# A change to a kernel

A Trainium2 kernel in raw Bass. Each change is traced through the code before it is run; then its result is given, and at the end why.

## The inputs

The reference program's inputs, by name, type and shape:

~~~text
x: float32 [32, 56, 56, 128]
L0_conv_norm1_g: float32 [128]
L0_conv_norm1_b: float32 [128]
L0_conv_qkv_w: float32 [384, 128]
L0_conv_qkv_b: float32 [384]
L0_conv_rel_pos_table: float32 [169, 16]
L0_conv_proj_w: float32 [128, 128]
L0_conv_proj_b: float32 [128]
L0_conv_norm2_g: float32 [128]
L0_conv_norm2_b: float32 [128]
L0_conv_fc1_w: float32 [512, 128]
L0_conv_fc1_b: float32 [512]
L0_conv_fc2_w: float32 [128, 512]
L0_conv_fc2_b: float32 [128]
~~~

## The kernel

This version passes the check below. Parts that the changes do not touch are left out, as marked.

~~~python
from contextlib import ExitStack
import numpy as np
import concourse.bass as bass
from concourse import mybir
F32 = mybir.dt.float32
F16 = mybir.dt.float16
ALU = mybir.AluOpType
ACT = mybir.ActivationFunctionType
AX_X = mybir.AxisListType.X
B, H, W, C = 32, 56, 56, 128
WS, SS = 7, 3
NH = 16
HD = C // NH
HID = 4 * C
CH = HID // C
NW = W // WS
WT = WS * WS
BT = NW * WT
NU = NW // 2
TP = 2 * W
PAIRS_OF_IMAGES = B // 2
BANDS = H // WS
STEPS = BANDS * PAIRS_OF_IMAGES
EDGE = (BANDS - 1) * PAIRS_OF_IMAGES
HB = NH // 2
NG, NR = 4, 4
GQ, EQ = 4, 4
HP = 64
MAX_ROW = 3
MASK_ROWS = 2 * WT
BIAS_ROWS = MASK_ROWS + 8
KP = HP + WT
VC = 32
EPS = 1e-5
HALVES = ((0, 4), (4, 7))
FC2_PARTS = ((0, 3), (3, 7))
HT = WS * TP // 2
W_SCALE = 64.0
LOW_SCALE = 2048.0
def swin_block_kernel(nc, x, wqT, wkT, wvT, wvpT, wpT, w1T, w2T, cols, rows, table_k, table_q, ident, eye,
                      mxq_fixed, own_rows, parts, classes_k, classes_q, spread, out):
    xr = x.rearrange("b h w c -> (b h) w c")
    outr = out.rearrange("b h w c -> (b h) w c")
    ctx = ExitStack()
    def sb(name, shape, dt=F32):
        return ctx.enter_context(nc.sbuf_tensor(name, shape, dt))
    def sem(name):
        return ctx.enter_context(nc.semaphore(name))
    with ctx:
        w_p = sb("w_p", [C, C])
        wq_hi, wq_lo, wk_hi, wk_lo, wv_hi, wv_lo = (
            sb(n, [C, C], F16) for n in ("wq_hi", "wq_lo", "wk_hi", "wk_lo", "wv_hi", "wv_lo"))
        w1_hi, w1_lo = (sb(n, [C, HID], F16) for n in ("w1_hi", "w1_lo"))
        w_2 = sb("w_2", [C, CH, C])
        col = sb("col", [C, 7 + CH])
        G1, B1, G2, B2, BQ, BK, BV, BF = range(8)
# ... lines 57 to 59 left out
        eye_k = sb("eye_k", [C, 4, 2, HP], F16)
        own = sb("own", [C, 2])
        is_part = sb("is_part", [C, 2])
        bias = sb("bias", [C, 2, HB * WT], F16)
        scrap = sb("scrap", [1, 1])
        half = sb("half", [TP, WS])
        x_in = sb("x_in", [TP, WS, C])
        st1, st2 = sb("st1", [TP, WS, 6]), sb("st2", [TP, WS, 6])
        mv1, mv2 = sb("mv1", [TP, WS, 2]), sb("mv2", [TP, WS, 2])
        ve1, ve2 = sb("ve1", [TP, WS]), sb("ve2", [TP, WS])
        rs1, rs2 = sb("rs1", [TP, WS]), sb("rs2", [TP, WS])
        mr1, mr2 = sb("mr1", [TP, WS]), sb("mr2", [TP, WS])
        nm1, nm2 = sb("nm1", [TP, WS]), sb("nm2", [TP, WS])
        z1, z2 = x_in, sb("z2", [TP, WS, C])
        yT_hi, yT_lo = ([sb(f"{n}{e}", [C, NW, 2, HP], F16) for e in range(2)] for n in ("yT_hi", "yT_lo"))
        q_hi, q_lo, k_hi, k_lo = (sb(n, [C, NW, 2, WT], F16) for n in ("q_hi", "q_lo", "k_hi", "k_lo"))
        mx_q = [sb(f"mx_q{e}", [C, GQ, 2 * BT], F16) for e in range(2)]
        mx_k = sb("mx_k", [C, GQ, EQ, 2 * BT], F16)
        st_q = [sb(f"st_q{e}", [C, EQ, GQ, 2 * BT], F16) for e in range(2)]
        st_k = [sb(f"st_k{e}", [C, GQ, 2 * BT], F16) for e in range(2)]
        neg_max = sb("neg_max", [C, EQ, NG, NW])
        neg_maxT = sb("neg_maxT", [C, 2, WT], F16)
        v_own = sb("v_own", [C, NW, NH, VC])
# ... lines 83 to 94 left out
        hid = sb("hid", [C, CH, WS * TP])
        y_out = sb("y_out", [TP, WS, C])
        bias_k, bias_q = (hid[:, j, :].rearrange("p (h q) -> p h q", h=NH) for j in range(2))
        part_hi, part_lo = (hid[:, 2, :].bitcast(F16).rearrange("p (a c) -> p a c", a=2)[:, a] for a in range(2))
        w_1, bv_wide = hid[:, 3, 0:HID], hid[:, 3, HID:HID + TP]
        w_q, w_k, w_v, w_vp = (oT_raw[:, k // 3, (k % 3) * C:(k % 3 + 1) * C] for k in range(4))
        strips_k, strips_q = (nc.dram_tensor(n, [WS, NH, (2 * WS - 1) * WS], F32, kind="Internal").ap()
                              for n in ("strips_k", "strips_q"))
        ps = ctx.enter_context(nc.psum_tensor("ps", [C, 8, 512], F32))
        def tokens_of(bank):
            return ps[:, bank:bank + 2, :].rearrange("p b (i c) -> p (b i) c", c=C)
        maxT_ps = ps[:, 6, NG * 2 * WT:NG * 2 * WT + KP]
        bp_ps, sums_ps = ps[0:TP, 6, 0:C], ps[:, 7, 2 * C:4 * C]
        (s_w, s_const, s_x, s_st1, s_ln1, s_ve1, s_rs1, s_mr1, s_nm1, s_z1, s_t1, s_qk, s_hi, s_lo,
         s_v, s_vown, s_mx_dma, s_rows, s_max, s_maxT, s_negT, s_st_dma, s_neg_dma, s_st, s_exp, s_pv,
         s_pv_sb, s_o_dma, s_sum_dma, s_rsum, s_r_hi, s_r_rest, s_r_lo, s_rr_dma, s_spread, s_oT, s_proj,
         s_xres_dma, s_xres, s_x1, s_st2, s_ln2, s_ve2, s_rs2, s_mr2, s_nm2, s_z2, s_x1b, s_t2, s_h_hi,
         s_h_lo, s_fc1, s_gelu, s_fc2, s_fin, s_stored, s_bd1, s_bd2, s_zero, s_init, s_initp, s_inita, s_bt,
         s_bv, s_bp_mm, s_vown_b, s_y_hi, s_y_lo, s_w_split) = (
            sem(n) for n in (
                "weights_in", "constants_in", "x_loaded", "stats1_done", "moments1_done", "var_eps1_done",
                "rstd1_done", "mean_rstd1_done", "neg_mean1_done", "z1_ready", "z1_transposed",
                "qk_projected", "qk_high_ready", "qk_low_ready", "v_projected", "v_own_ready",
                "max_operands_in", "max_logits_ready", "max_taken", "max_transposed", "neg_maxT_ready",
                "core_operands_in", "neg_max_in", "logits_ready", "exp_done", "pv_done", "pv_copied",
                "o_in", "sums_in", "r_sums_ready", "r_high_ready", "r_rest_ready", "r_low_ready",
                "r_rows_in", "r_spread", "oT_ready", "projected", "x_res_loaded", "x_res_biased",
                "x1_ready", "stats2_done", "moments2_done", "var_eps2_done", "rstd2_done",
                "mean_rstd2_done", "neg_mean2_done", "z2_ready", "x1_biased", "z2_transposed",
                "h_high_ready", "h_low_ready", "fc1_done", "gelu_done", "fc2_done", "y_ready", "y_stored",
                "strips_out", "bias_in", "bias_cleared", "vector_set_up", "gpsimd_set_up", "scalar_set_up",
                "set_up_step", "v_bias_wide", "proj_bias_ready", "v_own_second_ready", "y_high_ready", "y_low_ready", "weights_split"))
        N_MX, N_ST, N_NEG, N_O, N_SUM, N_RR = (16 * k for k in (5, 15, 4, 2, 2, 2))
        def v_place(im, b):
            rows_ = slice(HP * im, HP * im + WT)
            return v_own[rows_, 4 * b:4 * b + 4, :, :].rearrange("p w h (d s) -> p w h d s", s=4)[:, :, :, :, im]
        def v_made(im, b):
            rows_ = slice(HP * im, HP * im + WT)
            return ps[rows_, 7 - b, :].rearrange("p (w h d) -> p w h d", w=4, h=NH)
        def exists(n):
            return 0 <= n < STEPS
        def past(n, k):
            return n > k
        def loads(n, edge):
            return 64 * (n + 1) - 32 * EDGE if edge else 32 * (n + 1)
        def band_dmas(eng, dram, tile, n, edge, store, signal):
            for im in range(2):
                if edge:
                    base = (n - EDGE) * (2 * H) + im * H
                    pieces = ((base + H - WS + SS, 0, WS - SS), (base, WS - SS, SS))
                else:
                    base = (n % PAIRS_OF_IMAGES) * (2 * H) + (n // PAIRS_OF_IMAGES) * WS + SS + im * H
                    pieces = ((base, 0, WS),)
                for row, i0, k in pieces:
                    d = dram[bass.ds(row, k), :, :].rearrange("r w c -> w r c")
                    s = tile[W * im:W * im + W, i0:i0 + k, :]
                    eng.dma_start(d if store else s, s if store else d).then_inc(signal, 16)
        def turns(body):
            for t in range(-2, STEPS + 3):
                body(t, lambda n: n >= EDGE, lambda k: (t + k) % 2)
        N_W, N_CONST = 10, 7
        block = ctx.enter_context(nc.Block())
        @block.sync
        def _(sp):
            band_dmas(sp, xr, x_in, 0, False, False, s_x)
            for strips, table in ((strips_k, table_k), (strips_q, table_q)):
                lines = table.rearrange("h (a b) -> (h a) b", b=2 * WS - 1)
                for j in range(WS):
                    sp.dma_start(strips[j].rearrange("h (a b) -> (h a) b", b=WS),
                                 lines[:, WS - 1 - j:2 * WS - 1 - j]).then_inc(s_bd1, 16)
            for dst, src in ((w_q, wqT), (w_k, wkT), (w_v, wvT), (w_vp, wvpT), (w_p, wpT), (w_1, w1T), (col, cols)):
                sp.dma_start(dst[:, :], src).then_inc(s_w, 16)
            sp.dma_start(w_2[:, :, :], w2T.rearrange("(a p) n -> p a n", p=C)).then_inc(s_w, 16)
            sp.dma_start(proj_b[:, :], rows[0:1, :].to_broadcast([TP, C])).then_inc(s_w, 16)
            sp.dma_start(fc2_b[:, :], rows[1:2, :].to_broadcast([TP, C])).then_inc(s_w, 16)
            sp.wait_ge(s_bd1, 16 * 2 * WS)
            sp.wait_ge(s_zero, 1)
            for i in range(WS):
                span = slice((WS - 1 - i) * WS, (WS - 1 - i) * WS + WT)
                for copy in range(2):
                    r = copy * WT + WS * i
                    sp.dma_start(bias_k[r:r + WS, :, :], strips_k[:, :, span]).then_inc(s_bd2, 16)
                r = 32 * (i // 3) + 1 + i % 3
                sp.dma_start(bias_q[r:r + 4 * WS:4, :, :], strips_q[:, :, span]).then_inc(s_bd2, 16)
            sp.dma_start(bias_k[MASK_ROWS:BIAS_ROWS, :, :], classes_q).then_inc(s_bd2, 16)
            r = 32 * (WS // 3) + 1 + WS % 3
            sp.dma_start(bias_q[r:r + 4 * 8:4, :, :], classes_k).then_inc(s_bd2, 16)
            def neg(n, heads, par):
                for e in heads:
                    row = 32 * e + MAX_ROW
                    sp.dma_start(st_q[par][row:row + 1, e, :, :].rearrange("p g c -> p (g c)"),
                                 neg_maxT[32 * e:32 * (e + 1), :, :]).then_inc(s_neg_dma, 16)
            def body(t, edge, odd):
# ... lines 188 to 218 left out
                    neg(n, (2, 3), odd(0))
                n = t + 1
                if exists(n):
                    if past(n, 0):
                        sp.wait_ge(s_rows, NW * n)
                    else:
                        sp.wait_ge(s_init, 2)
                        sp.wait_ge(s_initp, 1)
                    sp.wait_ge(s_hi, 2 * n + 1)
                    for e in range(EQ):
                        sp.dma_start(mx_k[32 * e:32 * (e + 1):4, :, e, :],
                                     k_hi[32 * e:32 * (e + 1), :, :, :].rearrange("c w m q -> c (w m q)")
                                     ).then_inc(s_mx_dma, 16)
                    sp.wait_ge(s_hi, 2 * n + 2)
# ... lines 233 to 235 left out
                if exists(n):
                    sp.wait_ge(s_fin, 2 * (n + 1))
                    band_dmas(sp, outr, y_out, n, edge(n), True, s_stored)
                n = t + 1
                if exists(n):
                    if past(n, 1):
                        sp.wait_ge(s_st, NW * (n - 1))
                    if past(n, 0):
                        sp.wait_ge(s_st_dma, N_ST * n)
                    sp.wait_ge(s_lo, 2 * (n + 1))
                    for term, (qq, kk) in enumerate(((q_hi, k_hi), (q_hi, k_lo), (q_lo, k_hi))):
                        sp.dma_start(st_k[odd(1)][term:C:4, :, :],
                                     kk[:, :, :, :].rearrange("c w m q -> c (w m q)")).then_inc(s_st_dma, 16)
                        for e in range(EQ):
                            sp.dma_start(st_q[odd(1)][32 * e + term:32 * (e + 1):4, e, :, :],
                                         qq[32 * e:32 * (e + 1), :, :, :].rearrange("c w m q -> c (w m q)")
# ... lines 252 to 257 left out
            turns(body)
            sp.wait_ge(s_stored, loads(STEPS - 1, True))
        @block.gpsimd
        def _(pool):
            for dst, src in ((idn, ident), (own, own_rows), (is_part, parts), (sel, spread)):
                pool.dma_start(dst[:, :], src).then_inc(s_const, 16)
            pool.dma_start(eye_k[:, :, :, :], eye).then_inc(s_const, 16)
            for e in range(2):
                pool.dma_start(mx_q[e][:, :, :], mxq_fixed[e]).then_inc(s_const, 16)
            nc.gpsimd.memset(half[:, :], -0.5)
            for e in range(2):
                nc.gpsimd.memset(st_q[e][:, :, :, :], 0.0)
                nc.gpsimd.memset(yT_hi[e][:, :, :, :], 0.0)
                nc.gpsimd.memset(yT_lo[e][:, :, :, :], 0.0)
                last = nc.gpsimd.memset(st_k[e][:, :, :], 1.0)
            last.then_inc(s_initp, 1)
            def norm(n, s_mom, mv, ve, s_ve, rs, s_rs, mr, s_mr, nm, s_nm, src, z, s_free, s_z):
                pool.wait_ge(s_mom, n + 1)
                nc.gpsimd.tensor_scalar(ve[:, :], mv[:, :, 1], 1.0, EPS, ALU.mult, ALU.add).then_inc(s_ve, 1)
                pool.wait_ge(s_ve, n + 1)
                nc.gpsimd.tensor_tensor(rs[:, :], ve[:, :], half[:, :], ALU.pow).then_inc(s_rs, 1)
                pool.wait_ge(s_rs, n + 1)
                nc.gpsimd.tensor_tensor(mr[:, :], mv[:, :, 0], rs[:, :], ALU.mult).then_inc(s_mr, 1)
                pool.wait_ge(s_mr, n + 1)
                nc.gpsimd.tensor_scalar(nm[:, :], mr[:, :], -1.0, 0.0, ALU.mult, ALU.add).then_inc(s_nm, 1)
                pool.wait_ge(s_nm, n + 1)
                if past(n, 0):
                    pool.wait_ge(s_free, n)
                for i in range(WS):
                    last = nc.gpsimd.tensor_scalar(z[:, i, :], src[:, i, :], rs[:, i:i + 1], nm[:, i:i + 1],
                                                   ALU.mult, ALU.add)
                last.then_inc(s_z, 1)
            def body(t, edge, odd):
                n = t - 1
                if exists(n):
# ... lines 293 to 295 left out
                    nc.gpsimd.tensor_scalar(r_hi[:, :, :], sums[:, :, :], 1.0, 0.0,
                                            ALU.mult, ALU.add).then_inc(s_r_hi, 1)
                    pool.wait_ge(s_r_hi, n + 1)
                    nc.gpsimd.tensor_tensor(sums[:, :, :], sums[:, :, :], r_hi[:, :, :],
                                            ALU.subtract).then_inc(s_r_rest, 1)
                    pool.wait_ge(s_r_rest, n + 1)
                    nc.gpsimd.tensor_scalar(r_lo[:, :, :], sums[:, :, :], LOW_SCALE, 0.0,
                                            ALU.mult, ALU.add).then_inc(s_r_lo, 1)
                    if n == 0:
                        pool.wait_ge(s_w, 16 * N_W)
                        pool.wait_ge(s_init, 2)
                    pool.wait_ge(s_xres_dma, loads(n, edge(n)))
                    nc.gpsimd.tensor_tensor(x_res[:, :, :], x_res[:, :, :],
                                            proj_b[:, :].unsqueeze(1).to_broadcast([TP, WS, C]),
                                            ALU.add).then_inc(s_xres, 1)
                n = t - 2
                if exists(n):
                    if past(n, 0):
                        pool.wait_ge(s_fin, 2 * n)
                    nc.gpsimd.tensor_tensor(x1_b[:, :, :], x1[:, :, :],
                                            fc2_b[:, :].unsqueeze(1).to_broadcast([TP, WS, C]),
                                            ALU.add).then_inc(s_x1b, 1)
                n = t + 2
                if exists(n):
                    norm(n, s_ln1, mv1, ve1, s_ve1, rs1, s_rs1, mr1, s_mr1, nm1, s_nm1, x_in, z1, s_t1, s_z1)
                n = t - 1
                if exists(n):
                    norm(n, s_ln2, mv2, ve2, s_ve2, rs2, s_rs2, mr2, s_mr2, nm2, s_nm2, x1, z2, s_t2, s_z2)
            turns(body)
        @block.scalar
        def _(act):
            act.wait_ge(s_w, 16 * N_W)
            nc.scalar.mul(w_q, w_q, HD ** -0.5).then_inc(s_inita, 1)
            nc.scalar.mul(col[:, BQ:BQ + 1], col[:, BQ:BQ + 1], HD ** -0.5).then_inc(s_inita, 1)
            act.wait_ge(s_inita, 2)
            def load_table(function):
                nc.scalar.activation(scrap[:, :], col[0:1, 0:1], function)
            def exp_pair(n, w):
                if w >= 4 or past(n, 0):
                    act.wait_ge(s_pv, NU * n + w // 2 - 1)
                act.wait_ge(s_st, NW * n + w + 1)
                b = 2 + 2 * (w % 2)
                nc.scalar.activation(probs[0:KP, w % 4, :].rearrange("p (b c) -> p b c", b=2),
                                     ps[0:KP, b:b + 2, 0:HB * WT], ACT.Exp).then_inc(s_exp, 1)
            def copy_pv(n, u):
                act.wait_ge(s_pv, NU * n + u + 1)
                if u == 0 and past(n, 0):
                    act.wait_ge(s_o_dma, N_O * n)
                    act.wait_ge(s_sum_dma, N_SUM * n)
                nc.scalar.activation(pv_sb[:, :, 2 * u * WT:2 * (u + 1) * WT],
                                     ps[:, 6, 0:NG * 2 * WT].rearrange("p (g q) -> p g q", g=NG),
                                     ACT.Copy).then_inc(s_pv_sb, 1)
            def gelu(n, c):
                if c == 0 and past(n, 0):
                    act.wait_ge(s_fc2, 2 * n)
                act.wait_ge(s_fc1, CH * n + c + 1)
                bank = 2 + 2 * (c % 2)
                nc.scalar.activation(hid[:, c, :].rearrange("p (b q) -> p b q", b=2), ps[:, bank:bank + 2, 0:HT],
                                     ACT.Gelu, bias=col[:, BF + c:BF + c + 1], scale=1 / W_SCALE).then_inc(s_gelu, 1)
            def body(t, edge, odd):
                if exists(t - 1):
                    copy_pv(t - 1, NU - 1)
                n = t - 2
                if exists(n):
                    act.wait_ge(s_t2, n + 1)
                    if past(n, 0):
                        act.wait_ge(s_fc1, CH * n)
                    nc.scalar.activation(h_hi[:, :].rearrange("p (i c) -> p i c", c=TP),
                                         tokens_of(2)[:, 0:WS, 0:TP], ACT.Copy).then_inc(s_h_hi, 1)
                n = t + 1
                if exists(n):
                    act.wait_ge(s_t1, n + 1)
                    if past(n, 1):
                        act.wait_ge(s_v, 2 * (n - 1))
                    else:
                        act.wait_ge(s_initp, 1)
                    src = tokens_of(0)[:, 0:WS, 0:TP].rearrange("p i (m c) -> p i m c", m=2)
                    dst = yT_hi[odd(1)][:, :, :, 0:WT].rearrange("p w m (i j) -> p w m i j", i=WS)
                    last_w = NW - 1
                    kept = WS - SS
                    def put(o, a):
                        return nc.scalar.activation(o, a, ACT.Copy)
# ... lines 378 to 389 left out
                if exists(n):
                    if past(n, 0):
                        act.wait_ge(s_mx_dma, N_MX * n)
                        act.wait_ge(s_st_dma, N_ST * n)
                    for j, (hi, bank, b) in enumerate(((k_hi, 0, BK), (q_hi, 6, BQ))):
                        act.wait_ge(s_qk, 2 * n + j + 1)
                        nc.scalar.activation(hi[:, :, :, :].rearrange("p w m q -> p m w q"),
                                             ps[:, bank:bank + 2, 0:BT].rearrange("p m (w q) -> p m w q", w=NW),
                                             ACT.Identity, bias=col[:, b:b + 1]).then_inc(s_hi, 1)
                if exists(t - 2):
                    gelu(t - 2, 2)
# ... lines 401 to 404 left out
                if exists(n):
# ... lines 406 to 409 left out
                    for b in range(2):
                        act.wait_ge(s_v, 2 * n + b + 1)
                        nc.scalar.activation(v_place(1, b), v_made(1, b), ACT.Copy).then_inc(s_vown_b, 1)
                if exists(t):
# ... lines 414 to 419 left out
        def _(dve):
            steps = [0]
            def then(ins):
                steps[0] += 1
                ins.then_inc(s_bt, 1)
                dve.wait_ge(s_bt, steps[0])
            def stats(src, st, rows_):
                for i in range(*rows_):
                    last = nc.vector.bn_stats(st[:, i, :], src[:, i, :])
                return last
            def aggregate(n, st, s_st_, mv, s_mv):
                dve.wait_ge(s_st_, n + 1)
                for i in range(WS):
                    last = nc.vector.bn_aggr(mv[:, i, :], st[:, i, :])
                last.then_inc(s_mv, 1)
            def norm1(n, edge):
                dve.wait_ge(s_x, loads(n, edge(n)))
                if past(n, 0):
                    dve.wait_ge(s_z1, n)
                stats(x_in, st1, (0, WS)).then_inc(s_st1, 1)
                aggregate(n, st1, s_st1, mv1, s_ln1)
            nc.vector.memset(hid[:, 0:2, :], 0.0).then_inc(s_zero, 1)
            norm1(0, lambda n: False)
            nc.vector.memset(bv_wide, 0.0)
            nc.vector.memset(ps[:, 0:2, :], 0.0)
            then(nc.vector.memset(v_own[:, :, :, :], 0.0))
            dve.wait_ge(s_const, 16 * N_CONST)
            dve.wait_ge(s_w, 16 * N_W)
            for im in range(2):
                nc.vector.tensor_copy(v_own[0:KP, :, :, 2 + im].rearrange("p w h -> p (w h)"),
                                      own[0:KP, im:im + 1].to_broadcast([KP, NW * NH]))
            dve.wait_ge(s_inita, 2)
            dve.wait_ge(s_w_split, 1)
            then(nc.vector.tensor_tensor(col[:, BQ:BQ + 3], col[:, BQ:BQ + 3], sums_ps[:, C:C + 3], ALU.add))
            for ww, w_hi, w_lo in ((w_q, wq_hi, wq_lo), (w_k, wk_hi, wk_lo), (w_v, wv_hi, wv_lo)):
                then(nc.vector.tensor_scalar(ww, ww, col[:, G1:G1 + 1], None, ALU.mult))
                then(nc.vector.tensor_copy(w_hi[:, :], ww))
                then(nc.vector.tensor_tensor(w_lo[:, :], ww, w_hi[:, :], ALU.subtract))
            nc.vector.tensor_scalar(bv_wide, bv_wide, col[:, BV:BV + 1], None, ALU.add).then_inc(s_bv, 1)
            dve.wait_ge(s_bp_mm, 1)
            then(nc.vector.tensor_tensor(col[:, BF:BF + CH], col[:, BF:BF + CH], sums_ps[:, 0:CH], ALU.add))
            then(nc.vector.tensor_scalar(w_1, w_1, col[:, G2:G2 + 1], W_SCALE, ALU.mult, ALU.mult))
            then(nc.vector.tensor_copy(w1_hi[:, :], w_1))
            then(nc.vector.tensor_tensor(w1_lo[:, :], w_1, w1_hi[:, :], ALU.subtract))
            then(nc.vector.tensor_tensor(proj_b[:, :], proj_b[:, :], bp_ps, ALU.add))
            dve.wait_ge(s_bd2, 16 * (3 * WS + 2))
            flat_k = hid[:, 0, :]
            then(nc.vector.tensor_copy(part_hi, flat_k))
            then(nc.vector.tensor_tensor(part_lo, flat_k, part_hi, ALU.subtract))
            then(nc.vector.tensor_scalar(part_lo, part_lo, is_part[:, 1:2], None, ALU.mult))
            then(nc.vector.scalar_tensor_tensor(part_hi, part_hi, is_part[:, 0:1], part_lo, ALU.mult, ALU.add))
            nc.vector.tensor_copy(bias[:, :, :].rearrange("p b c -> p (b c)"), part_hi)
            then(nc.vector.tensor_copy(mx_k[:, :, :, :].rearrange("p g e (u k) -> p (g e) u k", k=WT),
                                       bias_q.unsqueeze(2).to_broadcast([C, NH, 2 * NW, WT])))
            nc.vector.tensor_copy(part_lo[:, 0:1], own[:, 0:1]).then_inc(s_init, 2)
            def finish(n, p, edge):
                i0, i1 = FC2_PARTS[p]
                if p == 1:
                    dve.wait_ge(s_x1b, n + 1)
                    if past(n, 0):
                        dve.wait_ge(s_stored, loads(n - 1, edge(n) and edge(n - 1)))
                dve.wait_ge(s_fc2, 2 * n + 2 - p)
                nc.vector.tensor_tensor(y_out[:, i0:i1, :],
                                        ps[0:TP, 7, 0:(i1 - i0) * C].rearrange("p (i c) -> p i c", c=C),
                                        x1_b[:, i0:i1, :], ALU.add).then_inc(s_fin, 1)
            def row_maxima(n, w):
                dve.wait_ge(s_rows, NW * n + w + 1)
                if w == 0 and past(n, 0):
                    dve.wait_ge(s_maxT, n)
                nc.vector.tensor_reduce(
                    neg_max[0:KP, :, :, w].rearrange("p e g -> p g e"),
                    ps[0:KP, 0:2, :].rearrange("p b (g c) -> p (b g) c", g=2)[:, :, 0:EQ * WT].rearrange(
                        "p g (e k) -> p g e k", k=WT),
                    AX_X, ALU.max, negate=True).then_inc(s_max, 1)
            def body(t, edge, odd):
                n = t - 2
                if exists(n):
                    dve.wait_ge(s_h_hi, n + 1)
                    high, low = (v[:, :].rearrange("p (i c) -> p i c", c=TP) for v in (h_hi, h_lo))
                    nc.vector.tensor_tensor(low, tokens_of(2)[:, 0:WS, 0:TP], high, ALU.subtract).then_inc(s_h_lo, 1)
                n = t
                if exists(n):
# ... lines 502 to 522 left out
                                                       ALU.subtract)
                    last.then_inc(s_y_lo, 1)
                n = t - 1
                if exists(n):
                    dve.wait_ge(s_sum_dma, N_SUM * (n + 1))
                    nc.vector.reciprocal(sums[:, :, :], sums[:, :, :]).then_inc(s_rsum, 1)
                if exists(t - 3):
                    finish(t - 3, 0, edge)
                n = t + 2
                if exists(n) and n != 0:
                    norm1(n, edge)
                n = t + 1
                if exists(n):
# ... lines 536 to 552 left out
                    def div(o, a_, r_):
                        return nc.vector.tensor_tensor(o, a_, r_, ALU.mult)
# ... lines 555 to 569 left out
                if exists(n):
# ... lines 571 to 573 left out
                    for p, (i0, i1) in enumerate(HALVES):
                        dve.wait_ge(s_proj, 2 * n + p + 1)
                        nc.vector.tensor_tensor(x1[:, i0:i1, :], tokens_of(0)[0:TP, i0:i1, :], x_res[:, i0:i1, :],
                                                ALU.add).then_inc(s_x1, 1)
                    dve.wait_ge(s_x1, 2 * (n + 1))
                n = t
                if exists(n):
                    dve.wait_ge(s_v, 2 * n + 2)
                    nc.vector.tensor_copy(v_place(0, 1), v_made(0, 1)).then_inc(s_vown, 1)
                for w in range(NW):
                    if exists(t + 1):
                        row_maxima(t + 1, w)
                    n = t - 1
                    if exists(n):
                        if w in (0, 1):
                            stats(x1, st2, (2 * w, 2 * w + 2))
# ... lines 590 to 597 left out
        def _(pe):
# ... lines 599 to 601 left out
            for c in range(CH):
                mm(sums_ps[:, c:c + 1], w_1[:, c * C:(c + 1) * C], col[:, B2:B2 + 1],
                   start=True, stop=True)
            pe.wait_ge(s_inita, 2)
            for c, ww in enumerate((w_q, w_k, w_vp)):
                last = mm(sums_ps[:, C + c:C + c + 1], ww, col[:, B1:B1 + 1], start=True, stop=True)
            last.then_inc(s_w_split, 1)
            pe.wait_ge(s_bv, 1)
            mm(bp_ps, bv_wide[:, :], w_p[:, :], start=True, stop=True).then_inc(s_bp_mm, 1)
            pe.wait_ge(s_inita, 2)
            pe.wait_ge(s_init, 2)
            def group(im, bank, g, step):
                first = (g % 2) * step
                return ps[HP * im:HP * im + WT, bank + g // 2, first:first + EQ * WT].rearrange("p (e q) -> p e q", e=EQ)
            def max_logits(n, w, edge):
                if w == 0:
                    pe.wait_ge(s_mx_dma, N_MX * (n + 1))
# ... lines 619 to 630 left out
            def max_transposed(n):
                pe.wait_ge(s_max, NW * (n + 1))
                if past(n, 0):
                    pe.wait_ge(s_pv_sb, NU * n)
                nc.tensor.transpose(maxT_ps[:, 0:KP], neg_max[0:KP, :, :, :].rearrange("p e g w -> p (e g w)"),
                                    idn[0:KP, 0:KP]).then_inc(s_maxT, 1)
            def logits(n, w, edge, par):
                if w == 0:
                    pe.wait_ge(s_st_dma, N_ST * (n + 1))
                    pe.wait_ge(s_neg_dma, N_NEG * (n + 1))
                    if past(n, 1):
                        pe.wait_ge(s_gelu, CH * (n - 1) - 1)
                    elif n == 1:
                        pe.wait_ge(s_exp, NW - 1)
                elif w == 1:
                    if past(n, 1):
                        pe.wait_ge(s_gelu, CH * (n - 1))
                    elif n == 1:
                        pe.wait_ge(s_exp, NW)
                else:
                    pe.wait_ge(s_exp, NW * n + w - 1)
                kind = 2 * edge(n) + (w == NW - 1)
                bank = 2 + 2 * (w % 2)
                for b in range(2):
                    for im in range(2):
                        mm(ps[HP * im:HP * (im + 1), bank + b, 0:HB * WT], eye_k[0:BIAS_ROWS, kind, im, :],
                           bias[0:BIAS_ROWS, b, :], start=True, stop=False)
                    for g in (2 * b, 2 * b + 1):
# ... lines 659 to 677 left out
            def fc1(n, c):
                if c == 0:
                    pe.wait_ge(s_h_lo, n + 1)
                elif c == 1 and exists(n + 1):
                    pe.wait_ge(s_exp, NW * (n + 2))
                elif c > 1:
                    pe.wait_ge(s_gelu, CH * n + c - 1)
                bank = 2 + 2 * (c % 2)
                for k, (ww, hh) in enumerate(((w1_hi, h_hi), (w1_hi, h_lo), (w1_lo, h_hi))):
# ... lines 687 to 690 left out
            def fc2(n, p, i):
# ... lines 692 to 704 left out
                if i == end - 1:
                    last.then_inc(s_fc2, 1)
            def body(t, edge, odd):
                if exists(t - 1):
                    pv(t - 1, NU - 1)
                n = t - 2
                if exists(n):
# ... lines 712 to 714 left out
                    else:
                        pe.wait_ge(s_gelu, CH * n)
                    for i in range(WS):
                        last = nc.tensor.transpose(tokens_of(2)[:, i, 0:TP], z2[:, i, :], idn[0:TP, 0:TP])
# ... lines 719 to 732 left out
                if exists(t - 2):
                    fc1(t - 2, 0)
                    fc1(t - 2, 1)
                n = t + 1
                if exists(n):
                    pe.wait_ge(s_y_lo, n + 1)
                    high, low = ([y[odd(1)][:, :, im, 0:WT] for im in range(2)] for y in (yT_hi, yT_lo))
                    for w_hi, w_lo, bank in ((wk_hi, wk_lo, 0), (wq_hi, wq_lo, 6)):
                        if bank == 6 and exists(t):
                            pe.wait_ge(s_negT, t + 1)
                        if bank == 6 and exists(t - 3):
                            pe.wait_ge(s_fin, 2 * (t - 3) + 2)
                        for k, (ww, yy) in enumerate(((w_hi, high), (w_hi, low), (w_lo, high))):
                            for im in range(2):
# ... lines 747 to 763 left out
                if exists(n):
                    if exists(t + 1):
                        pe.wait_ge(s_lo, 2 * (t + 2))
                    else:
                        pe.wait_ge(s_negT, t + 1)
                        if exists(t - 3):
                            pe.wait_ge(s_fin, 2 * (t - 3) + 2)
                    for b in range(2):
                        for w in range(4 * b, 4 * b + 4):
# ... lines 773 to 794 left out
def kernel(**inputs):
# ... lines 796 to 802 left out
    table = p["rel_pos_table"].T
# ... lines 804 to 809 left out
    mxq_fixed = np.zeros((2, C, GQ, NW, 2, WT), np.float16)
    mxq_fixed[:, place(i, j)] = np.eye(WT, dtype=np.float16)[None, :, None, None, None, :]
    eye = np.zeros((C, 4, 2, HP), np.float16)
    eye[0:2 * WT, :, :, 0:WT] = np.tile(np.eye(WT, dtype=np.float16), (2, 1))[:, None, None, :]
# ... lines 814 to 818 left out
    parts = np.zeros((C, 2), np.float32)
    parts[:, 0] = 1
    parts[WT:2 * WT] = (0, 1)
    own_rows = np.zeros((C, 2), np.float32)
    own_rows[0:WT, 0] = 1
    own_rows[HP:HP + WT, 1] = 1
    spread = np.zeros((2, NR, NG, NR, HD, NG), np.float16)
# ... lines 826 to 836 left out
        "table_k": table, "table_q": table[:, ::-1],
        "ident": np.eye(C, dtype=np.float32),
        "eye": eye, "mxq_fixed": mxq_fixed.reshape(2, C, GQ, 2 * BT), "own_rows": own_rows, "parts": parts,
        "classes_k": np.repeat(apart[:, None, :], NH, 1),
        "classes_q": np.repeat(classes[:, None, :].astype(np.float32), NH, 1),
        "spread": spread.reshape(2 * NH, C),
    }
    arrays = {k: np.ascontiguousarray(v) for k, v in arrays.items()}
    nc = bacc.Bacc("TRN2", target_bir_lowering=False, num_devices=1)
    aps = [nc.dram_tensor(f"in_{k}", list(v.shape), mybir.dt.from_np(v.dtype), kind="ExternalInput").ap()
           for k, v in arrays.items()]
    out = nc.dram_tensor("out_y", [B, H, W, C], F32, kind="ExternalOutput").ap()
    swin_block_kernel(nc, *aps, out)
# ... lines 850 to 852 left out
~~~

## The check

Each version is built for the chip and then run in the instruction-level simulator with its race detector on. The run must end, and the outputs must be finite and agree with the reference within bounds. A version can fail by a data race, a semaphore race, a deadlock, NaN or inf, wrong values, a read of memory that it has not written, or a refusal by the build. The simulator fills memory that was never written with NaN and refuses most reads of bytes that still belong to an earlier tile.

## Change 1, to the kernel above

~~~diff
--- before.py
+++ after.py
@@ -38,7 +38,7 @@
 W_SCALE = 64.0
 LOW_SCALE = 2048.0
 def swin_block_kernel(nc, x, wqT, wkT, wvT, wvpT, wpT, w1T, w2T, cols, rows, table_k, table_q, ident, eye,
-                      mxq_fixed, own_rows, parts, classes_k, classes_q, spread, out):
+                      mxq_fixed, own_rows, parts, classes_k, classes_q, spread, fills, out):
     xr = x.rearrange("b h w c -> (b h) w c")
     outr = out.rearrange("b h w c -> (b h) w c")
     ctx = ExitStack()
@@ -63,6 +63,7 @@
         bias = sb("bias", [C, 2, HB * WT], F16)
         scrap = sb("scrap", [1, 1])
         half = sb("half", [TP, WS])
+        scrap_v = sb("scrap_v", [1, 1])
         x_in = sb("x_in", [TP, WS, C])
         st1, st2 = sb("st1", [TP, WS, 6]), sb("st2", [TP, WS, 6])
         mv1, mv2 = sb("mv1", [TP, WS, 2]), sb("mv2", [TP, WS, 2])
@@ -109,7 +110,7 @@
          s_v, s_vown, s_mx_dma, s_rows, s_max, s_maxT, s_negT, s_st_dma, s_neg_dma, s_st, s_exp, s_pv,
          s_pv_sb, s_o_dma, s_sum_dma, s_rsum, s_r_hi, s_r_rest, s_r_lo, s_rr_dma, s_spread, s_oT, s_proj,
          s_xres_dma, s_xres, s_x1, s_st2, s_ln2, s_ve2, s_rs2, s_mr2, s_nm2, s_z2, s_x1b, s_t2, s_h_hi,
-         s_h_lo, s_fc1, s_gelu, s_fc2, s_fin, s_stored, s_bd1, s_bd2, s_zero, s_init, s_initp, s_inita, s_bt,
+         s_h_lo, s_fc1, s_gelu, s_fc2, s_fin, s_stored, s_bd1, s_bd2, s_zero, s_init, s_initp, s_inita, s_bt, s_bq1, s_bq2, s_fill, s_clear, s_mxk, s_qkv_w,
          s_bv, s_bp_mm, s_vown_b, s_y_hi, s_y_lo, s_w_split) = (
             sem(n) for n in (
                 "weights_in", "constants_in", "x_loaded", "stats1_done", "moments1_done", "var_eps1_done",
@@ -123,7 +124,7 @@
                 "mean_rstd2_done", "neg_mean2_done", "z2_ready", "x1_biased", "z2_transposed",
                 "h_high_ready", "h_low_ready", "fc1_done", "gelu_done", "fc2_done", "y_ready", "y_stored",
                 "strips_out", "bias_in", "bias_cleared", "vector_set_up", "gpsimd_set_up", "scalar_set_up",
-                "set_up_step", "v_bias_wide", "proj_bias_ready", "v_own_second_ready", "y_high_ready", "y_low_ready", "weights_split"))
+                "set_up_step", "strips_q_out", "bias_q_in", "fills_in", "psum_cleared", "mx_k_bias_ready", "qkv_weights_ready", "v_bias_wide", "proj_bias_ready", "v_own_second_ready", "y_high_ready", "y_low_ready", "weights_split"))
         N_MX, N_ST, N_NEG, N_O, N_SUM, N_RR = (16 * k for k in (5, 15, 4, 2, 2, 2))
         def v_place(im, b):
             rows_ = slice(HP * im, HP * im + WT)
@@ -157,28 +158,23 @@
         @block.sync
         def _(sp):
             band_dmas(sp, xr, x_in, 0, False, False, s_x)
-            for strips, table in ((strips_k, table_k), (strips_q, table_q)):
-                lines = table.rearrange("h (a b) -> (h a) b", b=2 * WS - 1)
-                for j in range(WS):
-                    sp.dma_start(strips[j].rearrange("h (a b) -> (h a) b", b=WS),
-                                 lines[:, WS - 1 - j:2 * WS - 1 - j]).then_inc(s_bd1, 16)
             for dst, src in ((w_q, wqT), (w_k, wkT), (w_v, wvT), (w_vp, wvpT), (w_p, wpT), (w_1, w1T), (col, cols)):
                 sp.dma_start(dst[:, :], src).then_inc(s_w, 16)
             sp.dma_start(w_2[:, :, :], w2T.rearrange("(a p) n -> p a n", p=C)).then_inc(s_w, 16)
             sp.dma_start(proj_b[:, :], rows[0:1, :].to_broadcast([TP, C])).then_inc(s_w, 16)
             sp.dma_start(fc2_b[:, :], rows[1:2, :].to_broadcast([TP, C])).then_inc(s_w, 16)
-            sp.wait_ge(s_bd1, 16 * 2 * WS)
+            lines = table_k.rearrange("h (a b) -> (h a) b", b=2 * WS - 1)
+            for j in range(WS):
+                sp.dma_start(strips_k[j].rearrange("h (a b) -> (h a) b", b=WS),
+                             lines[:, WS - 1 - j:2 * WS - 1 - j]).then_inc(s_bd1, 16)
+            sp.wait_ge(s_bd1, 16 * WS)
             sp.wait_ge(s_zero, 1)
             for i in range(WS):
                 span = slice((WS - 1 - i) * WS, (WS - 1 - i) * WS + WT)
                 for copy in range(2):
                     r = copy * WT + WS * i
                     sp.dma_start(bias_k[r:r + WS, :, :], strips_k[:, :, span]).then_inc(s_bd2, 16)
-                r = 32 * (i // 3) + 1 + i % 3
-                sp.dma_start(bias_q[r:r + 4 * WS:4, :, :], strips_q[:, :, span]).then_inc(s_bd2, 16)
             sp.dma_start(bias_k[MASK_ROWS:BIAS_ROWS, :, :], classes_q).then_inc(s_bd2, 16)
-            r = 32 * (WS // 3) + 1 + WS % 3
-            sp.dma_start(bias_q[r:r + 4 * 8:4, :, :], classes_k).then_inc(s_bd2, 16)
             def neg(n, heads, par):
                 for e in heads:
                     row = 32 * e + MAX_ROW
@@ -222,8 +218,7 @@
                     if past(n, 0):
                         sp.wait_ge(s_rows, NW * n)
                     else:
-                        sp.wait_ge(s_init, 2)
-                        sp.wait_ge(s_initp, 1)
+                        sp.wait_ge(s_mxk, 1)
                     sp.wait_ge(s_hi, 2 * n + 1)
                     for e in range(EQ):
                         sp.dma_start(mx_k[32 * e:32 * (e + 1):4, :, e, :],
@@ -242,6 +237,8 @@
                         sp.wait_ge(s_st, NW * (n - 1))
                     if past(n, 0):
                         sp.wait_ge(s_st_dma, N_ST * n)
+                    if not past(n, 1):
+                        sp.wait_ge(s_fill, 32 * (n + 1))
                     sp.wait_ge(s_lo, 2 * (n + 1))
                     for term, (qq, kk) in enumerate(((q_hi, k_hi), (q_hi, k_lo), (q_lo, k_hi))):
                         sp.dma_start(st_k[odd(1)][term:C:4, :, :],
@@ -265,12 +262,8 @@
             for e in range(2):
                 pool.dma_start(mx_q[e][:, :, :], mxq_fixed[e]).then_inc(s_const, 16)
             nc.gpsimd.memset(half[:, :], -0.5)
-            for e in range(2):
-                nc.gpsimd.memset(st_q[e][:, :, :, :], 0.0)
-                nc.gpsimd.memset(yT_hi[e][:, :, :, :], 0.0)
-                nc.gpsimd.memset(yT_lo[e][:, :, :, :], 0.0)
-                last = nc.gpsimd.memset(st_k[e][:, :, :], 1.0)
-            last.then_inc(s_initp, 1)
+            nc.gpsimd.memset(yT_hi[0][:, :, :, :], 0.0)
+            nc.gpsimd.memset(yT_lo[0][:, :, :, :], 0.0).then_inc(s_initp, 1)
             def norm(n, s_mom, mv, ve, s_ve, rs, s_rs, mr, s_mr, nm, s_nm, src, z, s_free, s_z):
                 pool.wait_ge(s_mom, n + 1)
                 nc.gpsimd.tensor_scalar(ve[:, :], mv[:, :, 1], 1.0, EPS, ALU.mult, ALU.add).then_inc(s_ve, 1)
@@ -318,16 +311,36 @@
                 n = t + 2
                 if exists(n):
                     norm(n, s_ln1, mv1, ve1, s_ve1, rs1, s_rs1, mr1, s_mr1, nm1, s_nm1, x_in, z1, s_t1, s_z1)
+                if t == -2:
+                    nc.gpsimd.memset(yT_hi[1][:, :, :, :], 0.0)
+                    nc.gpsimd.memset(yT_lo[1][:, :, :, :], 0.0).then_inc(s_initp, 1)
                 n = t - 1
                 if exists(n):
                     norm(n, s_ln2, mv2, ve2, s_ve2, rs2, s_rs2, mr2, s_mr2, nm2, s_nm2, x1, z2, s_t2, s_z2)
             turns(body)
         @block.scalar
         def _(act):
+            lines = table_q.rearrange("h (a b) -> (h a) b", b=2 * WS - 1)
+            for j in range(WS):
+                act.dma_start(strips_q[j].rearrange("h (a b) -> (h a) b", b=WS),
+                              lines[:, WS - 1 - j:2 * WS - 1 - j]).then_inc(s_bq1, 16)
+            act.wait_ge(s_bq1, 16 * WS)
+            act.wait_ge(s_zero, 1)
+            for i in range(WS):
+                span = slice((WS - 1 - i) * WS, (WS - 1 - i) * WS + WT)
+                r = 32 * (i // 3) + 1 + i % 3
+                act.dma_start(bias_q[r:r + 4 * WS:4, :, :], strips_q[:, :, span]).then_inc(s_bq2, 16)
+            r = 32 * (WS // 3) + 1 + WS % 3
+            act.dma_start(bias_q[r:r + 4 * 8:4, :, :], classes_k).then_inc(s_bq2, 16)
             act.wait_ge(s_w, 16 * N_W)
             nc.scalar.mul(w_q, w_q, HD ** -0.5).then_inc(s_inita, 1)
             nc.scalar.mul(col[:, BQ:BQ + 1], col[:, BQ:BQ + 1], HD ** -0.5).then_inc(s_inita, 1)
             act.wait_ge(s_inita, 2)
+            for e in range(2):
+                act.dma_start(st_q[e][:, :, :, :].rearrange("p e g c -> p (e g c)"),
+                              fills[0:1, :].to_broadcast([C, EQ * GQ * 2 * BT])).then_inc(s_fill, 16)
+                act.dma_start(st_k[e][:, :, :].rearrange("p g c -> p (g c)"),
+                              fills[1:2, 0:GQ * 2 * BT].to_broadcast([C, GQ * 2 * BT])).then_inc(s_fill, 16)
             def load_table(function):
                 nc.scalar.activation(scrap[:, :], col[0:1, 0:1], function)
             def exp_pair(n, w):
@@ -368,7 +381,7 @@
                     if past(n, 1):
                         act.wait_ge(s_v, 2 * (n - 1))
                     else:
-                        act.wait_ge(s_initp, 1)
+                        act.wait_ge(s_initp, n + 1)
                     src = tokens_of(0)[:, 0:WS, 0:TP].rearrange("p i (m c) -> p i m c", m=2)
                     dst = yT_hi[odd(1)][:, :, :, 0:WT].rearrange("p w m (i j) -> p w m i j", i=WS)
                     last_w = NW - 1
@@ -441,37 +454,43 @@
             nc.vector.memset(hid[:, 0:2, :], 0.0).then_inc(s_zero, 1)
             norm1(0, lambda n: False)
             nc.vector.memset(bv_wide, 0.0)
-            nc.vector.memset(ps[:, 0:2, :], 0.0)
-            then(nc.vector.memset(v_own[:, :, :, :], 0.0))
+            then(nc.vector.memset(ps[:, 0:2, :], 0.0))
+            nc.vector.memset(scrap_v[:, :], 0.0).then_inc(s_clear, 1)
             dve.wait_ge(s_const, 16 * N_CONST)
             dve.wait_ge(s_w, 16 * N_W)
-            for im in range(2):
-                nc.vector.tensor_copy(v_own[0:KP, :, :, 2 + im].rearrange("p w h -> p (w h)"),
-                                      own[0:KP, im:im + 1].to_broadcast([KP, NW * NH]))
             dve.wait_ge(s_inita, 2)
             dve.wait_ge(s_w_split, 1)
             then(nc.vector.tensor_tensor(col[:, BQ:BQ + 3], col[:, BQ:BQ + 3], sums_ps[:, C:C + 3], ALU.add))
-            for ww, w_hi, w_lo in ((w_q, wq_hi, wq_lo), (w_k, wk_hi, wk_lo), (w_v, wv_hi, wv_lo)):
+            nc.vector.tensor_scalar(bv_wide, bv_wide, col[:, BV:BV + 1], None, ALU.add).then_inc(s_bv, 1)
+            for ww, w_hi, w_lo in ((w_k, wk_hi, wk_lo), (w_q, wq_hi, wq_lo), (w_v, wv_hi, wv_lo)):
                 then(nc.vector.tensor_scalar(ww, ww, col[:, G1:G1 + 1], None, ALU.mult))
                 then(nc.vector.tensor_copy(w_hi[:, :], ww))
                 then(nc.vector.tensor_tensor(w_lo[:, :], ww, w_hi[:, :], ALU.subtract))
-            nc.vector.tensor_scalar(bv_wide, bv_wide, col[:, BV:BV + 1], None, ALU.add).then_inc(s_bv, 1)
             dve.wait_ge(s_bp_mm, 1)
             then(nc.vector.tensor_tensor(col[:, BF:BF + CH], col[:, BF:BF + CH], sums_ps[:, 0:CH], ALU.add))
-            then(nc.vector.tensor_scalar(w_1, w_1, col[:, G2:G2 + 1], W_SCALE, ALU.mult, ALU.mult))
-            then(nc.vector.tensor_copy(w1_hi[:, :], w_1))
-            then(nc.vector.tensor_tensor(w1_lo[:, :], w_1, w1_hi[:, :], ALU.subtract))
             then(nc.vector.tensor_tensor(proj_b[:, :], proj_b[:, :], bp_ps, ALU.add))
-            dve.wait_ge(s_bd2, 16 * (3 * WS + 2))
-            flat_k = hid[:, 0, :]
-            then(nc.vector.tensor_copy(part_hi, flat_k))
-            then(nc.vector.tensor_tensor(part_lo, flat_k, part_hi, ALU.subtract))
-            then(nc.vector.tensor_scalar(part_lo, part_lo, is_part[:, 1:2], None, ALU.mult))
-            then(nc.vector.scalar_tensor_tensor(part_hi, part_hi, is_part[:, 0:1], part_lo, ALU.mult, ALU.add))
-            nc.vector.tensor_copy(bias[:, :, :].rearrange("p b c -> p (b c)"), part_hi)
-            then(nc.vector.tensor_copy(mx_k[:, :, :, :].rearrange("p g e (u k) -> p (g e) u k", k=WT),
-                                       bias_q.unsqueeze(2).to_broadcast([C, NH, 2 * NW, WT])))
-            nc.vector.tensor_copy(part_lo[:, 0:1], own[:, 0:1]).then_inc(s_init, 2)
+            nc.vector.memset(scrap_v[:, :], 0.0).then_inc(s_qkv_w, 1)
+            def set_up_maxima():
+                dve.wait_ge(s_bq2, 16 * (WS + 1))
+                then(nc.vector.tensor_copy(mx_k[:, :, :, :].rearrange("p g e (u k) -> p (g e) u k", k=WT),
+                                           bias_q.unsqueeze(2).to_broadcast([C, NH, 2 * NW, WT])))
+                nc.vector.memset(scrap_v[:, :], 0.0).then_inc(s_mxk, 1)
+            def set_up_rest():
+                then(nc.vector.memset(v_own[:, :, :, :], 0.0))
+                for im in range(2):
+                    nc.vector.tensor_copy(v_own[0:KP, :, :, 2 + im].rearrange("p w h -> p (w h)"),
+                                          own[0:KP, im:im + 1].to_broadcast([KP, NW * NH]))
+                then(nc.vector.tensor_scalar(w_1, w_1, col[:, G2:G2 + 1], W_SCALE, ALU.mult, ALU.mult))
+                then(nc.vector.tensor_copy(w1_hi[:, :], w_1))
+                then(nc.vector.tensor_tensor(w1_lo[:, :], w_1, w1_hi[:, :], ALU.subtract))
+                dve.wait_ge(s_bd2, 16 * (2 * WS + 1))
+                flat_k = hid[:, 0, :]
+                then(nc.vector.tensor_copy(part_hi, flat_k))
+                then(nc.vector.tensor_tensor(part_lo, flat_k, part_hi, ALU.subtract))
+                then(nc.vector.tensor_scalar(part_lo, part_lo, is_part[:, 1:2], None, ALU.mult))
+                then(nc.vector.scalar_tensor_tensor(part_hi, part_hi, is_part[:, 0:1], part_lo, ALU.mult, ALU.add))
+                then(nc.vector.tensor_copy(bias[:, :, :].rearrange("p b c -> p (b c)"), part_hi))
+                nc.vector.memset(scrap_v[:, :], 0.0).then_inc(s_init, 2)
             def finish(n, p, edge):
                 i0, i1 = FC2_PARTS[p]
                 if p == 1:
@@ -526,6 +545,8 @@
                 if exists(n):
                     dve.wait_ge(s_sum_dma, N_SUM * (n + 1))
                     nc.vector.reciprocal(sums[:, :, :], sums[:, :, :]).then_inc(s_rsum, 1)
+                if t == -1:
+                    set_up_maxima()
                 if exists(t - 3):
                     finish(t - 3, 0, edge)
                 n = t + 2
@@ -580,6 +601,8 @@
                 if exists(n):
                     dve.wait_ge(s_v, 2 * n + 2)
                     nc.vector.tensor_copy(v_place(0, 1), v_made(0, 1)).then_inc(s_vown, 1)
+                if t == -1:
+                    set_up_rest()
                 for w in range(NW):
                     if exists(t + 1):
                         row_maxima(t + 1, w)
@@ -608,8 +631,7 @@
             last.then_inc(s_w_split, 1)
             pe.wait_ge(s_bv, 1)
             mm(bp_ps, bv_wide[:, :], w_p[:, :], start=True, stop=True).then_inc(s_bp_mm, 1)
-            pe.wait_ge(s_inita, 2)
-            pe.wait_ge(s_init, 2)
+            pe.wait_ge(s_clear, 1)
             def group(im, bank, g, step):
                 first = (g % 2) * step
                 return ps[HP * im:HP * im + WT, bank + g // 2, first:first + EQ * WT].rearrange("p (e q) -> p e q", e=EQ)
@@ -649,6 +671,8 @@
                         pe.wait_ge(s_exp, NW)
                 else:
                     pe.wait_ge(s_exp, NW * n + w - 1)
+                if n == 0 and w == 0:
+                    pe.wait_ge(s_init, 2)
                 kind = 2 * edge(n) + (w == NW - 1)
                 bank = 2 + 2 * (w % 2)
                 for b in range(2):
@@ -736,6 +760,8 @@
                 n = t + 1
                 if exists(n):
                     pe.wait_ge(s_y_lo, n + 1)
+                    if n == 0:
+                        pe.wait_ge(s_qkv_w, 1)
                     high, low = ([y[odd(1)][:, :, im, 0:WT] for im in range(2)] for y in (yT_hi, yT_lo))
                     for w_hi, w_lo, bank in ((wk_hi, wk_lo, 0), (wq_hi, wq_lo, 6)):
                         if bank == 6 and exists(t):
@@ -840,6 +866,7 @@
         "classes_k": np.repeat(apart[:, None, :], NH, 1),
         "classes_q": np.repeat(classes[:, None, :].astype(np.float32), NH, 1),
         "spread": spread.reshape(2 * NH, C),
+        "fills": np.repeat(np.array([[0], [1]], np.float16), EQ * GQ * 2 * BT, 1),
     }
     arrays = {k: np.ascontiguousarray(v) for k, v in arrays.items()}
     nc = bacc.Bacc("TRN2", target_bir_lowering=False, num_devices=1)
~~~

### Trace

1. Hunks in order.
   - Signature gains `fills`; new tile `scrap_v` [1,1].
   - Seven semaphores: s_bq1, s_bq2, s_fill, s_clear, s_mxk, s_qkv_w and their names.
   - sync: the table_q strips and bias_q loads leave; the table_k strips move after the weights; s_bd1 totals 7 DMAs.
   - sync, mx_k DMAs: s_init and s_initp waits become s_mxk.
   - sync, st DMAs: new wait `s_fill, 32 * (n + 1)` for n = 0, 1.
   - gpsimd: st_q and st_k memsets leave; yT[0] is cleared before the loop, yT[1] at t = -2; s_initp reaches 2.
   - scalar: issues strips_q, bias_q and the four fills of st_q and st_k; its yT wait becomes `s_initp, n + 1`.
   - vector: set-up reordered, split into set_up_maxima and set_up_rest at t = -1.
   - tensor: s_init becomes s_clear, with s_qkv_w before the first q/k projection and s_init before the first logits.
   - host: array `fills`, [2, 12544] fp16.

2. strips_q and bias_q. Scalar waits `s_bq1, 16 * WS` = 112, the total of its 7 DMAs, then `s_zero, 1`, which follows the clear of hid[:, 0:2, :]. It issues 7 + 1 bias_q DMAs; vector waits `s_bq2, 16 * (WS + 1)` = 128, again the total. The sync side likewise: s_bd1 112, s_bd2 16 × 15 = 240 for 14 + 1 DMAs. Each wait is the full sum, so no other increment can stand in.

3. Does moving `s_bv` earlier break a bank or a value? sums_ps[:, C:C+3] is read under `then`, so col[:, BV] (index 6 in 4..6) is final before bv_wide uses it. The tensor engine then writes bp_ps in bank 6 while vector works in SBUF. Vector waits s_bp_mm before reading sums_ps in bank 7 and bp_ps in bank 6. The memset of bv_wide precedes the waited PSUM clear on the same in-order queue.

4. The tensor engine's lost wait on s_init. It covered idn, eye_k and mx_q (s_const), the weights, and the PSUM clear. Now s_clear comes before `dve.wait_ge(s_const, 16 * N_CONST)`, so is idn safe? The tensor engine still waits `s_bv, 1`, which vector raises after that constant wait and after s_w. The clear of banks 0 and 1 is covered by s_clear, raised after `then(memset(ps))`. The removed second s_inita wait repeats an earlier one.

5. Projection weights: `if n == 0: pe.wait_ge(s_qkv_w, 1)` precedes the matmuls into banks 0 and 6. s_qkv_w follows all three hi/lo splits and the read of bp_ps, so the bank 6 overwrite is ordered. Scalar's read of col[:, BK] follows s_qk, hence s_qkv_w.

6. Deadlock question for t = -1. Vector runs set_up_maxima (needs only s_bq2), then norm1(1) and the q/k work, then set_up_rest (needs only s_bd2), then row_maxima(0, ·). sync issues all bias_k DMAs before its loop, and scalar all bias_q DMAs before its loop. mx_k DMAs need s_mxk and s_hi; neither depends on set_up_rest. Logits of step 0 wait for s_init, raised in t = -1. No cycle appears in the printed lines.

7. v_own is now cleared at t = -1. Its first outside writer is scalar's v_place(1, b) for n = 0, after s_v. The tensor engine waits `s_lo, 2 * (t + 2)` = 4 before V at t = 0; the low parts of step 1 come on vector in a later turn than set_up_rest. The clear is therefore finished.

8. set_up_rest's buffers: part_hi and part_lo are in hid[:, 2], w_1 in hid[:, 3], bias_k in hid[:, 0]; gelu(0, ·) first writes hid at t = 2. w1_hi, w1_lo and bias are complete at s_init, which logits(0) awaits. proj_b's reader on gpsimd also still waits s_init.

9. yT. Gpsimd raises s_initp after yT[0], then after yT[1]. Scalar waits 1 for n = 0 and 2 for n = 1. Both increments are by one in-order engine instruction stream, so value 1 means the first clear. Memsets of yT_hi and yT_lo are per partition, with no cross-core read between them.

10. The fills. For e = 0 then 1, scalar issues `st_q[e]` `.then_inc(s_fill, 16)` and `st_k[e]` `.then_inc(s_fill, 16)`. No wait stands between the four DMAs. Totals: 32 for e = 0, 64 for all. Types are fp16 on both sides, so no cast is asked of this queue; widths 16 × 784 = 12544 and 4 × 784 = 3136 match the slices of `fills`.

11. Consumers. At t = -1, n = 0, odd(1) = 0: sync waits `s_fill, 32 * (n + 1)` = 32, then writes st_k[0] and st_q[0]. At t = 0, n = 1 it waits 64 and writes st_k[1], st_q[1]. Can 32 come from anything but the two e = 0 DMAs? The e = 1 DMAs may be in flight with them and raise the same semaphore. The Trainium skill's DMA page states that completion is not FIFO per issuing engine, and that two DMAs in flight sharing one semaphore can let a threshold pass before the first has landed, since each engine's completions count separately. So 32 may be, for example, part counts of all four, with st_q[0] still being filled.

12. Does another wait of sync order it? Next comes `s_lo, 2 * (n + 1)`, raised by vector; nothing printed makes vector or scalar wait on s_fill. `s_st_dma` is skipped for n = 0. s_mxk and s_hi do not concern s_fill. Scalar's later work is merely issued after the DMA issues, which is not their completion. Time makes the fills likely done by then, yet no edge says so.

13. Contrast with the waits beside it: s_w, s_const, s_bq2 and s_bd2 wait for totals, where the mixture cannot matter. The n = 1 wait of 64 is also a total and sound. Only the wait of 32 is partial, with 64 possibly outstanding.

14. Remaining places: scrap_v is written four times by vector with `then` waits between them. mx_q's q rows are written after s_mxk, which follows s_const. `neg` writes come later on sync than the n = 0 fill wait. Lines left out of body and logits are not needed for the finding.

15. Weighing: most of the reordering closes. The partial wait on s_fill at n = 0 can be met by the increments of the e = 1 fills. A race detector sees this whatever the actual timing, and the ambiguous wait comes before the memory overlap on st_q[0] and st_k[0] that would follow. The forecast is a semaphore race on s_fill, with a data race on those tiles as its consequence.

Verdict before the run: it fails with a semaphore race (chance of passing: 12 in 100).

### Result

The version failed with a semaphore race.

~~~text
SemaphoreRace: SP (I-100) waits for semaphore $165 fills_in >= 32, which can be met by Activation (I-12500) (incremented it to 16), Activation (I-12501) (incremented it to 32) and also by Activation (I-12502) (incremented it to 48), Activation (I-12503) (incremented it to 64): on hardware the wait may pass after either.
~~~

## Trying a fix

Steps 10 and 11 found this fault: SP (I-100) waits for `fills_in` >= 32 at n = 0, while Activation I-12502 and I-12503, the fills for e = 1, can supply counts meant from I-12500 and I-12501. Waiting for the total, 64, removes the mixture and needs no new semaphore.

~~~diff
--- before.py
+++ after.py
@@ -238,6 +238,6 @@
                     if past(n, 0):
                         sp.wait_ge(s_st_dma, N_ST * n)
-                    if not past(n, 1):
-                        sp.wait_ge(s_fill, 32 * (n + 1))
+                    if not past(n, 0):
+                        sp.wait_ge(s_fill, 64)
                     sp.wait_ge(s_lo, 2 * (n + 1))
                     for term, (qq, kk) in enumerate(((q_hi, k_hi), (q_hi, k_lo), (q_lo, k_hi))):
~~~

Four fills add 16 each, so 64 means that all have landed. `sync` then writes the step 0 operands, and its program order covers the step 1 tiles. All fills are issued before the scalar loop and need nothing from `sync` beyond its set-up loads, so no deadlock should arise. The remaining risk is a second fault hidden in the large reordering, such as a set-up value used in a left-out line before its clear is complete. Chance of passing: 83 in 100.

The patched version passed the check.

The pass confirms that a wait for the full 64 removes the ambiguous threshold; the patched version was not run on a chip. It adds more order than needed: the step 0 operand DMAs now also wait for the fills of `st_q[1]` and `st_k[1]`, an overlap that the partial wait was meant to allow. The rest of change 1 stays. The step 1 writes are covered by program order on `sync`.

## Why change 1 failed

The rule is in the Trainium skill's DMA page: completion is not FIFO per issuing engine, and two DMAs in flight on one semaphore can satisfy a threshold early.

The kernel before the change filled these tiles with gpsimd memsets, and sync waited for `s_initp` before its first `mx_k` DMAs, which precede its DMAs into these tiles.

A chip could be harmed too: a late fill may overwrite rows sync has just written to `st_q[0]` or `st_k[0]`. That harm is not run.

The trace in hindsight. Step 11 decided it, by asking whether 32 could come from anything but the e = 0 pair; step 13 confirmed that only this wait is partial. The recounted figures hold: waits of 112, 128 and 240, and fill widths 12544 and 3136. One count is false: step 1 says seven new semaphores, but it lists six and the diff adds six; nothing in the argument rests on it. Steps 7 and 12 place the `s_lo` increments on vector, and step 14 the mx_q row writes, all from left-out lines. The patched version keeps the rest of the reordering and passed, so the run shows, under this check, no fault in the places that steps 2 to 9 examined. The data race that step 15 foresaw as a consequence was not reported; the wait for the total orders those writes.

To carry over. When set-up fills become DMAs issued together on one semaphore, check that each wait is for the total of everything that may be in flight on it; a partial threshold needs its own semaphore per group, or a later group that is issued only after the wait or after the earlier group has landed.
